# A change to a kernel

A Trainium2 kernel in raw Bass for eight cores. Each change is traced through the code before it is run; then its result is given, and at the end why.

## The inputs

From the reference program:

~~~python
kernel_name = 'mk_macaron_d2_jaxref_r8_dd94d2'
~~~

The reference program's inputs, by name, type and shape, before any split over the cores:

~~~text
L0_attn_x_bld: float32 [16, 512, 128]
L0_attn_Wq: float32 [128, 16, 64]
L0_attn_Wkv_down: float32 [128, 32]
L0_attn_Wk_up: float32 [32, 16, 64]
L0_attn_Wv_up: float32 [32, 16, 64]
L0_attn_Wout: float32 [16, 64, 128]
L0_ffn_gate_w: float32 [128, 8]
L0_ffn_gate_b: float32 [8]
L0_ffn_expert_w: float32 [8, 128, 128]
L0_ffn_expert_b: float32 [8, 128]
L1_attn_w_qkv: float32 [128, 3072]
L1_attn_w_out: float32 [1024, 128]
L1_attn_b_out: float32 [128]
L1_attn_w_th: float32 [16, 16]
L1_ffn_prototypes: float32 [32, 128]
L1_ffn_B: float32 [32, 16, 128]
L1_ffn_A: float32 [32, 128, 16]
L1_ffn_bias: float32 [32, 128]
L1_ffn_temp: float32 []
~~~

## The kernel

This version passes the check below. Parts that the changes do not touch are left out, as marked.

~~~python
import concourse.bass as bass
from concourse import mybir
from contextlib import ExitStack
F32 = mybir.dt.float32
BF16 = mybir.dt.bfloat16
F32R = mybir.dt.float32r
ALU = mybir.AluOpType
ACT = mybir.ActivationFunctionType
AX = mybir.AxisListType
P = 128
CORES = 8
NB, L, D = 16 // CORES, 512, 128
NT = L // P
H, HD = 16, 64
HG = 4
NG = H // HG
NC = H // 2
NE = 8
LD = 32
NPROTO, RANK = 32, 16
NR = NPROTO * RANK
QW = 32
NW = L // QW
KW = 65
DL = P // H
EPS = 1e-5
GATE_MIN = 0.1
MASKED = -1e30
BIG = 1e30
def bc(ap, dim, n):
    shape = list(ap.shape)
    return ap.unsqueeze(dim).broadcast_to(shape[:dim] + [n] + shape[dim:])
class Signal:
    def __init__(self, nc, name, per=1):
        self.sem, self.per = nc.alloc_semaphore(name), per
    def at(self, use, k=None):
        return use * self.per + (self.per if k is None else k)
class Chain(Signal):
    def begin(self, use):
        self.count = use * self.per
    def step(self):
        self.count += 1
        return self.count
class Side:
    def __init__(self, stages):
        self.stages, self.plan = stages, []
        self.start([], 1)
    def start(self, plan, slots):
        assert not self.plan
        self.plan, self.length, self.slots, self.slot = list(plan), len(plan), slots, 0
    def run_to(self, left):
        while len(self.plan) > left:
            stage, use, b, t = self.plan.pop(0)
            self.stages[stage](use, b, t)
    def tick(self, n=1):
        self.slot += n
        self.run_to(max(0, self.length - self.length * self.slot // self.slots))
    def finish(self):
        self.run_to(0)
# ... lines 60 to 89 left out
    def pool_rstd(self, pool, u):
        nc, m = self.nc, self.m
        pool.wait_ge(self.stats_done.sem, self.stats_done.at(u))
        nc.gpsimd.tensor_tensor(self.var_eps[:, :], self.var[:, :], m.eps[:, :], ALU.add).then_inc(self.ve_done.sem, 1)
        pool.wait_ge(self.ve_done.sem, self.ve_done.at(u))
        nc.gpsimd.tensor_tensor(self.rstd[:, :], self.var_eps[:, :], m.neg_half[:, :], ALU.pow).then_inc(self.rstd_done.sem, 1)
# ... lines 96 to 105 left out
    def tensor(self, pe, u, bank):
        nc, m = self.nc, self.m
        pe.wait_ge(self.xn_done.sem, self.xn_done.at(u))
        for k in range(NT):
            last = nc.tensor.transpose(bank[:, k * P:(k + 1) * P], self.xn[:, k, :], m.ident[:, :])
        last.then_inc(self.turned.sem, 1)
    def scalar(self, act, u, bank, xnT):
        act.wait_ge(self.turned.sem, self.turned.at(u))
        self.nc.scalar.copy(xnT, bank[:, 0:L]).then_inc(self.out.sem, 1)
class Moe:
    TICKS = 21
    TILE_AT = (10, 14, 16, 18)
    def __init__(self, nc, sb, m):
        self.nc, self.m = nc, m
        self.norm = Norm(nc, sb, m, "moe")
        self.lg = sb("moe_logits", [P, NT, NE])
        self.ex = sb("moe_exp", [P, NT, NE])
        self.small = sb("moe_small", [P, 6, NT])
        self.w = sb("moe_w", [P, NT, 32])
# ... lines 125 to 137 left out
    def mixed(self, use, k):
        return self.mix.at(use, 4 * (k + 1) + (k > 0))
    def vector(self, dve):
# ... lines 141 to 151 left out
        def add_high(use, b, k):
            dve.wait_ge(mix.sem, self.mixed(use, k))
            dve.wait_ge(self.summed.sem, self.summed.at(use, k + 1))
            xk = m.x[:, b * NT + k, :]
            nc.vector.tensor_tensor(xk, xk, self.total[:, k % 2], ALU.add).then_inc(self.done.sem, 1)
        def tick(use, b, t):
# ... lines 158 to 167 left out
            elif t == 6:
                gate.begin(use)
                dve.wait_ge(self.logits.sem, self.logits.at(use))
                nc.vector.tensor_tensor(lg[:, :, :], m.side[1][:, 0:NT * NE].rearrange("p (k e) -> p k e", e=NE),
                                        bc(m.gate_b[:, :], 1, NT), ALU.add).then_inc(gate.sem, 1)
                dve.wait_ge(gate.sem, gate.step())
                nc.vector.tensor_reduce(small[:, 0, :], lg[:, :, :], AX.X, ALU.max).then_inc(gate.sem, 1)
                dve.wait_ge(gate.sem, gate.step())
                nc.vector.tensor_tensor(lg[:, :, :], lg[:, :, :], bc(small[:, 0, :], 2, NE), ALU.subtract).then_inc(self.centred.sem, 1)
            elif t == 8:
                dve.wait_ge(self.e_done.sem, self.e_done.at(use))
# ... lines 179 to 181 left out
                dve.wait_ge(gate.sem, gate.step())
                nc.vector.tensor_tensor(ex[:, :, :], ex[:, :, :], bc(small[:, 2, :], 2, NE), ALU.mult).then_inc(gate.sem, 1)
                dve.wait_ge(gate.sem, gate.step())
                nc.vector.scalar_tensor_tensor(lg[:, :, :], ex[:, :, :], GATE_MIN, ex[:, :, :],
# ... lines 186 to 193 left out
                dve.wait_ge(gate.sem, gate.step())
                nc.vector.scalar_tensor_tensor(w[:, :, 0:NE], lg[:, :, :], 0.5, bc(small[:, 5, :], 2, NE),
                                               ALU.mult, ALU.mult).then_inc(self.w_done.sem, 1)
                mix.begin(use)
                dve.wait_ge(self.w_done.sem, self.w_done.at(use))
            elif t == 12:
                dve.wait_ge(self.bias_ps.sem, self.bias_ps.at(use))
                dve.wait_ge(mix.sem, mix.count)
                xb = m.x[:, b * NT:(b + 1) * NT, :]
                nc.vector.tensor_tensor(xb, xb, m.side[0].rearrange("p (k o) -> p k o", o=D), ALU.add).then_inc(mix.sem, 1)
                mix.step()
            if t in self.TILE_AT:
                add_low(use, b, self.TILE_AT.index(t))
            if t in (14, 16, 18, 20):
                add_high(use, b, (t - 14) // 2)
        return tick
    def scalar(self, act):
        nc, m = self.nc, self.m
        def tick(use, b, t):
            if t == 4:
                self.norm.scalar(act, use, m.side[0], self.xnT[:, :])
            elif t == 7:
                act.wait_ge(self.centred.sem, self.centred.at(use))
                nc.scalar.activation(self.ex[:, :, :], self.lg[:, :, :], ACT.Exp).then_inc(self.e_done.sem, 1)
            elif t == 10:
                act.wait_ge(self.wt_ps.sem, self.wt_ps.at(use))
                nc.scalar.copy(self.wT[:, :], m.side[1][:, 0:P]).then_inc(self.wt_sb.sem, 1)
            elif t in (12, 14, 16, 18):
                k = (t - 12) // 2
                act.wait_ge(self.w_done.sem, self.w_done.at(use))
                act.wait_ge(self.y_high.sem, self.y_high.at(use, k + 1))
                if k >= 2:
                    act.wait_ge(self.summed.sem, self.summed.at(use, k - 1))
                for e in range(4, NE):
                    last = nc.scalar.activation(self.part[:, k % 2, e - 4], m.side[1][:, (e - 4) * D:(e - 3) * D],
                                                ACT.Copy, scale=self.w[:, k, e:e + 1])
                last.then_inc(self.parts.sem, 1)
        return tick
    def pool(self, pool):
        nc = self.nc
        def tick(use, b, t):
            if t == 1:
                self.norm.pool_rstd(pool, use)
            elif t in (13, 15, 17, 19):
                k = (t - 13) // 2
                q = k % 2
                pool.wait_ge(self.parts.sem, self.parts.at(use, k + 1))
                nc.gpsimd.tensor_tensor(self.sum2[:, q], self.part[:, q, 0:2], self.part[:, q, 2:4], ALU.add).then_inc(self.pairs.sem, 1)
                pool.wait_ge(self.pairs.sem, self.pairs.at(use, k + 1))
                if k >= 2:
                    pool.wait_ge(self.done.sem, self.done.at(use, k - 1))
                nc.gpsimd.tensor_tensor(self.total[:, q], self.sum2[:, q, 0], self.sum2[:, q, 1], ALU.add).then_inc(self.summed.sem, 1)
        return tick
    def tensor(self, pe):
        nc, m, norm = self.nc, self.m, self.norm
        def experts(k, half, signal):
            nc.tensor.matmul(m.side[half], self.xnT[:, k * P:(k + 1) * P], m.expert_w[:, half * L:(half + 1) * L],
                             start=True, stop=True).then_inc(signal.sem, 1)
        def tick(use, b, t):
            if t == 3:
                if use in m.side_free_for_moe:
                    pe.wait_ge(*m.side_free_for_moe[use])
                norm.tensor(pe, use, m.side[0])
            elif t == 5:
                pe.wait_ge(norm.out.sem, norm.out.at(use))
                for k in range(NT):
                    last = nc.tensor.matmul(m.side[1][:, k * NE:(k + 1) * NE], self.xnT[:, k * P:(k + 1) * P],
                                            m.gate_w[:, :], start=True, stop=True)
                last.then_inc(self.logits.sem, 1)
            elif t == 9:
                pe.wait_ge(self.w_done.sem, self.w_done.at(use))
                nc.tensor.transpose(m.side[1][:, 0:P], self.w[:, :, :].rearrange("p k e -> p (k e)"),
                                    m.ident[:, :]).then_inc(self.wt_ps.sem, 1)
                experts(0, 0, self.y_low)
            elif t == 11:
                pe.wait_ge(self.wt_sb.sem, self.wt_sb.at(use))
                experts(0, 1, self.y_high)
                pe.wait_ge(self.mix.sem, self.mixed(use, 0))
                nc.tensor.matmul(m.side[0], self.wT[:, :], m.expert_b[:, :, :].rearrange("p k o -> p (k o)"),
                                 start=True, stop=True).then_inc(self.bias_ps.sem, 1)
            elif t in (13, 15, 17):
                k = (t - 11) // 2
                pe.wait_ge(self.mix.sem, self.mixed(use, k - 1) + (k == 1))
                experts(k, 0, self.y_low)
                pe.wait_ge(self.parts.sem, self.parts.at(use, k))
                experts(k, 1, self.y_high)
        return tick
class Proto:
    TICKS = 25
    LAST = 2 * NB - 1
    def __init__(self, nc, sb, m):
        self.nc, self.m = nc, m
        self.norm = Norm(nc, sb, m, "proto")
        t = lambda name: sb("proto_" + name, [P, NT, NPROTO])
        self.squares_out = sb("proto_squares_out", [P, NT, D])
        self.x2 = sb("proto_x2", [P, NT])
        self.d2, self.eq, self.rest, self.key = t("d2"), t("eq"), t("rest"), t("key")
        self.first, self.second, self.w = t("first"), t("second"), t("w")
        self.dist = sb("proto_dist", [P, 2, NT])
        self.small = sb("proto_small", [P, 10, NT])
        self.wT = sb("proto_wT", [P, P])
        self.hw = sb("proto_hw", [P, 2, NPROTO, RANK])
        self.hwT = sb("proto_hwT", [P, NR // P, L])
        self.xnT = sb("proto_xnT", [P, L])
        s = lambda name, per=1: Signal(nc, "proto_" + name, per)
        self.cross, self.sq, self.pair_done, self.dist_done = s("cross_products"), s("xn_squares"), s("two_smallest"), s("distances")
        self.gap, self.e_done, self.w_done = s("distance_gap"), s("second_exp"), s("weights")
        self.wt_ps, self.wt_sb = s("weightsT"), s("weightsT_copied")
        self.h, self.hw_done, self.ht, self.ht_sb = s("down", NT), s("down_weighted", NT), s("downT", NT), s("downT_copied", NT)
        self.o, self.done = s("up"), s("x_added")
        self.near = Chain(nc, "proto_distance_steps", 3)
        self.top = Chain(nc, "proto_nearest_steps", 16)
    def down_bank(self, use, k):
        return self.m.main[k] if use == self.LAST else self.m.side[0]
    def turn_bank(self, use, k):
        return self.m.main[NT + k % 2] if use == self.LAST else self.m.side[1]
    def vector(self, dve):
        nc, m, norm = self.nc, self.m, self.norm
        d2, eq, key, first, second, small, top, near = self.d2, self.eq, self.key, self.first, self.second, self.small, self.top, self.near
        def smallest(value, onehot, at, done):
            v, kmax = small[:, at, :], small[:, at + 1, :]
            nc.vector.tensor_reduce(v, value, AX.X, ALU.min).then_inc(top.sem, 1)
            dve.wait_ge(top.sem, top.step())
            nc.vector.tensor_tensor(eq[:, :, :], value, bc(v, 2, NPROTO), ALU.is_equal).then_inc(top.sem, 1)
            dve.wait_ge(top.sem, top.step())
            nc.vector.tensor_tensor(key[:, :, :], eq[:, :, :], bc(m.rank_back[:, :], 1, NT), ALU.mult).then_inc(top.sem, 1)
            dve.wait_ge(top.sem, top.step())
            nc.vector.tensor_reduce(kmax, key[:, :, :], AX.X, ALU.max).then_inc(top.sem, 1)
            dve.wait_ge(top.sem, top.step())
            nc.vector.tensor_tensor(onehot, key[:, :, :], bc(kmax, 2, NPROTO), ALU.is_equal).then_inc(done.sem, 1)
        def weigh(use, k):
            dve.wait_ge(self.h.sem, self.h.at(use, k + 1))
            if k >= 2:
                dve.wait_ge(self.ht.sem, self.ht.at(use, k - 1))
            nc.vector.tensor_tensor(self.hw[:, k % 2], self.down_bank(use, k).rearrange("p (n r) -> p n r", r=RANK),
                                    bc(self.w[:, k, :], 2, RANK), ALU.mult).then_inc(self.hw_done.sem, 1)
        def tick(use, b, t):
            if t == 0:
                if use:
                    dve.wait_ge(self.done.sem, self.done.at(use - 1))
                dve.wait_ge(*m.x_for_proto[use])
                norm.vector_stats(dve, use, b)
            elif t == 2:
                norm.vector_apply(dve, use, b)
            elif t == 6:
                near.begin(use)
                dve.wait_ge(self.cross.sem, self.cross.at(use))
                nc.vector.scalar_tensor_tensor(d2[:, :, :], m.side[1][:, 0:P].rearrange("p (k n) -> p k n", n=NPROTO),
                                               -2.0, bc(m.proto_sq[:, :], 1, NT), ALU.mult, ALU.add).then_inc(near.sem, 1)
                dve.wait_ge(near.sem, near.step())
                dve.wait_ge(self.sq.sem, self.sq.at(use))
                nc.vector.tensor_tensor(d2[:, :, :], d2[:, :, :], bc(self.x2[:, :], 2, NPROTO), ALU.add).then_inc(near.sem, 1)
                dve.wait_ge(near.sem, near.step())
# ... lines 347 to 406 left out
    def pool(self, pool):
        nc, m = self.nc, self.m
        def tick(use, b, t):
            if t == 1:
                self.norm.pool_rstd(pool, use)
            elif t == 9:
                pool.wait_ge(self.pair_done.sem, self.pair_done.at(use))
                nc.gpsimd.tensor_tensor(self.dist[:, :, :], self.small[:, 0:3:2, :], m.half[:, :, :], ALU.pow).then_inc(self.dist_done.sem, 1)
        return tick
    def tensor(self, pe):
        nc, m, norm = self.nc, self.m, self.norm
        def down(use, k):
            if k and use != self.LAST:
                pe.wait_ge(self.hw_done.sem, self.hw_done.at(use, k))
            nc.tensor.matmul(self.down_bank(use, k), self.xnT[:, k * P:(k + 1) * P], m.BT[:, :, :].rearrange("p c r -> p (c r)"),
                             start=True, stop=True).then_inc(self.h.sem, 1)
# ... lines 423 to 433 left out
        def up(use, k):
            pe.wait_ge(self.ht_sb.sem, self.ht_sb.at(use, k + 1))
            for q in range(NR // P):
                last = nc.tensor.matmul(m.side[0][:, k * D:(k + 1) * D], self.hwT[:, q, k * P:(k + 1) * P], m.AT[:, q, :],
                                        start=False, stop=(k == NT - 1 and q == NR // P - 1), skip_group_check=True)
            if k == NT - 1:
                last.then_inc(self.o.sem, 1)
# ... lines 441 to 472 left out
class Fold:
    TICKS = 7
    def __init__(self, nc, sb, m):
# ... lines 476 to 482 left out
        self.per_g = nc.dram_tensor("products_per_g", [H, D, D], F32, kind="Internal").ap()
        self.per_h = nc.dram_tensor("products_per_h", [H, D, D], F32, kind="Internal").ap()
# ... lines 485 to 507 left out
        def mix(n):
            if n:
                pe.wait_ge(self.copied.sem, n)
            nc.tensor.matmul(m.side[(n + 1) % 2], m.kron[:, :, :].rearrange("p h l -> p (h l)"),
                             m.rows[:, n * L:(n + 1) * L], start=True, stop=True).then_inc(self.products.sem, 1)
# ... lines 513 to 528 left out
        def copy_mixed(n):
            act.wait_ge(self.products.sem, n + 2)
            nc.scalar.copy(m.fold_buf[:, n * L:(n + 1) * L], m.side[(n + 1) % 2]).then_inc(self.copied.sem, 1)
# ... lines 532 to 543 left out
    def pool(self, pool):
        return lambda use, b, t: None
    def sync(self, sp):
        m = self.m
        sp.dma_start(self.per_g.rearrange("g d o -> d g o"), m.fold_buf[:, :].rearrange("p (g o) -> p g o", o=D)).then_inc(self.rows_out.sem, 16)
        sp.wait_ge(self.rows_out.sem, 16)
        sp.dma_start(m.rows[:, :], self.per_g.rearrange("g (l e) o -> (g l) (e o)", l=DL)).then_inc(self.rows_in.sem, 16)
        sp.wait_ge(self.rows_in.sem, 16)
        sp.wait_ge(self.copied.sem, 5)
        sp.dma_start(self.per_h.rearrange("h (l e) o -> (h l) (e o)", l=DL), m.fold_buf[:, :]).then_inc(self.m1_out.sem, 16)
        sp.wait_ge(self.m1_out.sem, 16)
        sp.dma_start(m.M1[:, :, :], self.per_h.rearrange("h d o -> d h o")).then_inc(self.m1_in.sem, 16)
        sp.wait_ge(self.m1_in.sem, 16)
class Latent:
    NU = NT * NG
    UNITS = NB * NU
    STEPS = UNITS + 5
    NPJ = H + 2
    NORM_STEP = 9
    PROLOGUE = 5 + 2 + HG
# ... lines 564 to 578 left out
    def allocate(self, sb):
# ... lines 580 to 589 left out
        self.zT = sb("latent_zT", [P, NB, NT, NG, P])
        self.psS, self.psJ, self.psZ = self.m.main[0:2], self.m.main[2:5], self.m.main[5][:, 0:P]
    def unit(self, u):
        return u // self.NU, u % NT, u % self.NU // NT
    def halves(self, u):
        before = sum(1 + (v % NT >= 2) for v in range(u))
        n = (self.unit(u)[1] + 1) * P
        return before, [(0, n)] if n <= 2 * P else [(0, 2 * P), (2 * P, n)]
    def turns(self, u):
        return [("turn", u, k) for k in range(self.unit(u)[1] + 1)] if 0 <= u < self.UNITS else []
    def projections(self, step):
        group, i = step // NT + 1, step % NT
        if step >= self.UNITS - NT:
            return []
        b, g = divmod(group, NG)
        jobs = ([[0], [1, 2], [3], [4, 5]] if g == 0 else [[2 + g * HG + j] for j in range(HG)])[i]
        return [("proj", b, n) for n in jobs]
    def outs(self, u):
        return [("out", self.unit(u)[0], self.unit(u)[1])] if 0 <= u < self.UNITS and self.unit(u)[2] == NG - 1 else []
    def by_dve(self, job):
        qb, k = self.unit(job[1])[1], job[2]
        return (qb == 3 and k in (1, 3)) or (qb == 2 and k == 1)
    def bank(self, job):
        return self.psJ[self.jobs.index(job) % 3]
    def turned_through(self, u):
        return sum(j[1] <= u for j in self.turn_jobs)
    def copies(self, dve, n):
        return sum(self.by_dve(j) == dve for j in self.turn_jobs[:n])
# ... lines 618 to 640 left out
        def maximum(u, j):
            if u >= self.UNITS:
                return
            dve.wait_ge(self.scores.sem, self.scores.at(u, j + 1))
            nc.vector.tensor_reduce(self.nmax[:, u % 2, j:j + 1], self.psS[(u * HG + j) % 2][:, 0:(self.unit(u)[1] + 1) * P],
                                    AX.X, ALU.max, negate=True).then_inc(self.mx.sem, 1)
        def invert(u):
            if 0 <= u < self.UNITS:
                dve.wait_ge(self.exp.sem, self.exp.at(u))
                nc.vector.reciprocal(self.rinv[:, u % 4, :], self.rsum[:, u % 4, :]).then_inc(self.inv.sem, 1)
        def copy_back(jobs):
            for job in jobs:
                if self.by_dve(job):
                    _, u, k = job
                    dve.wait_ge(self.turned.sem, self.turn_jobs.index(job) + 1)
                    nc.vector.tensor_copy(self.pT[:, u % 2, k, :], self.bank(job)).then_inc(self.back[True].sem, 1)
        def add(outs):
            for job in outs:
                _, b, qb = job
                dve.wait_ge(self.o.sem, self.o.at(b, qb + 1))
                xq = m.x[:, b * NT + qb, :]
                nc.vector.tensor_tensor(xq, xq, self.bank(job)[:, 0:D], ALU.add).then_inc(self.added.sem, 1)
# ... lines 663 to 696 left out
        def raise_(b, n):
            if n != 1:
                act.wait_ge(self.proj.sem, self.proj.at(b, n + 1))
                nc.scalar.copy(self.qS[:, (n - 2) % (2 * HG), :] if n else self.latS[:, b, :],
                               self.bank(("proj", b, n))).then_inc(self.high.sem, 1)
# ... lines 702 to 710 left out
        def copy_back(jobs):
            for job in jobs:
                if not self.by_dve(job):
                    _, u, k = job
                    act.wait_ge(self.turned.sem, self.turn_jobs.index(job) + 1)
                    nc.scalar.copy(self.pT[:, u % 2, k, :], self.bank(job)).then_inc(self.back[False].sem, 1)
        def copy_z(u):
            if 0 <= u < self.UNITS:
                b, qb, g = self.unit(u)
                act.wait_ge(self.z.sem, self.z.at(u))
                nc.scalar.copy(self.zT[:, b, qb, g, :], self.psZ).then_inc(self.z_sb.sem, 1)
# ... lines 722 to 749 left out
        def normalise(u):
            if 0 <= u < self.UNITS:
                pool.wait_ge(self.inv.sem, self.inv.at(u))
                for start, end in self.halves(u)[1]:
                    pu = self.p[:, u % 4, :, start:end]
                    nc.gpsimd.tensor_tensor(pu, pu, bc(self.rinv[:, u % 4, :], 2, end - start), ALU.mult).then_inc(self.normed.sem, 1)
# ... lines 756 to 769 left out
        def take(job):
            n, planned = next(taken)
            assert planned == job, (planned, job)
            if n >= 3:
                pe.wait_ge(*self.freed(self.jobs[n - 3]))
            return self.psJ[n % 3]
        def turn_norm(b):
            norm.tensor(pe, b, take(("norm", b, 0)))
# ... lines 778 to 857 left out
class Local:
    NBK, WB = L // P, P // QW
    NPJ = H + NG
# ... lines 861 to 873 left out
    def allocate(self, sb):
# ... lines 875 to 885 left out
        self.rinv = sb("local_rinv", [P, 2, H])
        self.psS, self.psP, self.psZ = self.m.main[0:2], self.m.main[2:4], self.m.main[4:6]
    def xnT_of(self, b):
        return self.xnT[:, b % 2, QW - 1:QW - 1 + L]
    def copy_projection(self, copy, b, n):
        if n < H:
            return copy(self.qT[:, n, :], self.psZ[n % 2][:, :])
        w = (n - H) * self.WB
        return copy(self.xwin[:, b % 2, w:w + self.WB, :], self.psZ[n % 2][0:KW, :].rearrange("k (w d) -> k w d", d=D))
# ... lines 895 to 919 left out
        def windows(b):
            dve.wait_ge(norm.out.sem, norm.out.at(b))
            xnT, kwin = self.xnT[:, b % 2], self.kwin[:, b % 2]
            nc.vector.tensor_copy(kwin[:, :, 0:QW], xnT[:, 0:L].rearrange("p (w k) -> p w k", k=QW))
            nc.vector.tensor_copy(kwin[:, :, QW:2 * QW], xnT[:, QW:QW + L].rearrange("p (w k) -> p w k", k=QW))
            nc.vector.tensor_copy(kwin[:, :, 2 * QW:KW], bc(xnT[:, QW - 1:QW], 1, NW)).then_inc(self.keys.sem, 1)
        def projection(b, n):
            dve.wait_ge(self.proj.sem, self.proj.at(b, n + 1))
            self.copy_projection(nc.vector.tensor_copy, b, n).then_inc(self.proj_dve.sem, 1)
            side.tick()
        def maximum(b, u):
            bk, g = divmod(u, NG)
            dve.wait_ge(self.scores.sem, self.scores.at(b, u + 1))
            nc.vector.tensor_reduce(self.nmax[:, bk % 2, g * HG:(g + 1) * HG],
                                    self.psS[u % 2][:, 0:HG * KW].rearrange("p (h k) -> p h k", k=KW),
                                    AX.X, ALU.max, negate=True).then_inc(self.mx.sem, 1)
        def invert(b, u):
            bk, g = divmod(u, NG)
            dve.wait_ge(self.exp.sem, self.exp.at(b, u + 1))
            hs = slice(g * HG, (g + 1) * HG)
            nc.vector.reciprocal(self.rinv[:, bk % 2, hs], self.rsum[:, bk % 2, hs]).then_inc(self.inv.sem, 1)
        def copy_z(b, n):
            dve.wait_ge(self.z.sem, self.z.at(b, n + 1))
            nc.vector.tensor_copy(self.zT[:, :, n * QW:(n + 1) * QW], self.psZ[1][:, :].rearrange("p (h q) -> p h q", q=QW)).then_inc(self.z_dve.sem, 1)
        def copy_back(b, u):
            bk, g = divmod(u, NG)
            dve.wait_ge(self.turned.sem, self.turned.at(b, u + 1))
            nc.vector.tensor_copy(self.pT[:, bk % 2, g * HG:(g + 1) * HG, :],
                                  self.psP[1][0:KW, :].rearrange("k (h q) -> k h q", q=P)).then_inc(self.back_dve.sem, 1)
# ... lines 949 to 1025 left out
        def projection(b, n):
            act.wait_ge(self.proj.sem, self.proj.at(b, n + 1))
            self.copy_projection(nc.scalar.copy, b, n).then_inc(self.proj_act.sem, 1)
            side.tick()
# ... lines 1030 to 1037 left out
        def copy_z(b, n):
            act.wait_ge(self.z.sem, self.z.at(b, n + 1))
            nc.scalar.copy(self.zT[:, :, n * QW:(n + 1) * QW], self.psZ[0][:, :].rearrange("p (h q) -> p h q", q=QW)).then_inc(self.z_act.sem, 1)
        def copy_back(b, u):
            bk, g = divmod(u, NG)
            act.wait_ge(self.turned.sem, self.turned.at(b, u + 1))
            nc.scalar.copy(self.pT[:, bk % 2, g * HG:(g + 1) * HG, :],
                           self.psP[0][0:KW, :].rearrange("k (h q) -> k h q", q=P)).then_inc(self.back_act.sem, 1)
# ... lines 1046 to 1166 left out
        for g in range(NG):
            turn(0, g)
        for b in range(NB):
            for bk in range(1, self.NBK):
                u, w = bk * NG, (bk - 1) * self.WB
                score(b, u)
                side.tick()
                if bk > 1:
                    turn(b, u - 1)
                side.tick()
                score(b, u + 1)
                side.tick()
                attend(b, w)
                side.tick()
                score(b, u + 2)
                side.tick()
                attend(b, w + 1)
                side.tick()
                score(b, u + 3)
                side.tick()
                attend(b, w + 2)
                side.tick()
                turn(b, u)
                side.tick()
                attend(b, w + 3)
                side.tick()
                turn(b, u + 1)
                side.tick()
                turn(b, u + 2)
                side.tick()
            more = b + 1 < NB
            pe.wait_ge(self.z_dve.sem, self.z_dve.at(b, 6))
            if more:
                side.finish()
                norm.tensor(pe, b + 1, self.psZ[1])
                pe.wait_ge(norm.out.sem, norm.out.at(b + 1))
            pe.wait_ge(self.z_act.sem, self.z_act.at(b, 6))
            if more:
                project(b + 1, 0)
                project(b + 1, 1)
            turn(b, H - 1)
            if more:
                for n in range(2, self.NPJ):
                    project(b + 1, n)
            for g in range(NG):
                if more:
                    score(b + 1, g)
                attend(b, NW - self.WB + g)
            if more:
                pe.wait_ge(self.back_act.sem, self.back_act.at(b))
                pe.wait_ge(self.back_dve.sem, self.back_dve.at(b))
                turn(b + 1, 0)
                turn(b + 1, 1)
            pe.wait_ge(self.z_act.sem, self.z_act.at(b))
            nc.tensor.matmul(self.psZ[0][:, 0:2], m.M_first[:, :], self.xnT[:, b % 2, QW - 1:QW + 1], start=True, stop=True).then_inc(self.first.sem, 1)
            pe.wait_ge(self.z_dve.sem, self.z_dve.at(b))
            for h in range(H):
                last = nc.tensor.matmul(self.psZ[1][:, :], m.M1[:, h, :], self.zT[:, h, :], start=(h == 0), stop=(h == H - 1))
            last.then_inc(self.o.sem, 1)
            if more:
                turn(b + 1, 2)
                turn(b + 1, 3)
            pe.wait_ge(self.o_sb.sem, self.o_sb.at(b))
            for k in range(NT):
                last = nc.tensor.transpose(self.psZ[1][:, k * D:(k + 1) * D], self.ot[:, k * P:(k + 1) * P], m.ident[:, :])
            last.then_inc(self.oT.sem, 1)
            side.finish()
            side.start(m.after_local[b], self.SLOTS1)
        side.finish()
def prepare(nc, m, a, sb, side_of):
    sem = lambda name: nc.alloc_semaphore("prep_" + name)
    cleared, filled, ident_ready = sem("cleared"), sem("filled"), sem("ident_ready")
    causal_ready, rows_cleared, window_steps, masks_ready = sem("masks_causal"), sem("masks_cleared"), sem("window_steps"), sem("masks_ready")
    made, copied = sem("made"), sem("copied")
    first_loaded, bias_loaded = sem("first_weights_loaded"), sem("biases_loaded")
    latent_loaded, proto_loaded, local_loaded = sem("latent_weights_loaded"), sem("proto_weights_loaded"), sem("local_weights_loaded")
    wqkv = sb("wqkv", [P, 3, NC, P])
    wo1 = sb("wo1", [P, NC, D])
    wo0 = sb("wo0", [P, NC, D])
    wq0 = sb("wq0", [P, NC, P])
    wku = sb("wku", [LD, NC, P])
    wvu = sb("wvu", [LD, NC, P])
    Bn = sb("Bn", [P, NR // P, P])
    An = sb("An", [P, NR])
    protos = sb("protos", [NPROTO, P])
    T1 = sb("T1", [P, 3, NC, P])
    T0q = sb("T0q", [P, NC, P])
    T0k = sb("T0k", [P, NC, LD])
    T0v = sb("T0v", [P, NC, LD])
    causal = sb("causal32", [P, P])
    window = sb("window32", [P, 2, HG, KW])
    back = sb("rank_int", [P, NPROTO], mybir.dt.int32)
    first_loads = [
        (m.gate_w[:, :], a["gate_w"]),
        (m.gate_b[:, :], a["gate_b"].partition_broadcast(P)),
        (m.expert_w[:, :].rearrange("d (e o) -> d e o", o=D), a["expert_w"].rearrange("e d o -> d e o")),
    ]
    latent_loads = [
        (wq0[:, :, :].rearrange("p c n -> p (c n)"), a["Wq0"].rearrange("d h k -> d (h k)")),
        (wku[:, :, :].rearrange("p c n -> p (c n)"), a["Wk_up"].rearrange("d h k -> d (h k)")),
        (wvu[:, :, :].rearrange("p c n -> p (c n)"), a["Wv_up"].rearrange("d h k -> d (h k)")),
        (wo0[:, :, :], a["Wout0"].rearrange("h k o -> (h k) o").rearrange("(c p) o -> p c o", p=P)),
        (m.Wdown[:, :].rearrange("d (r c) -> d r c", c=LD), bc(a["Wkv_down"], 1, HG)),
    ]
    proto_loads = [
        (protos[:, :], a["prototypes"]),
        (Bn[:, :, :], a["Bf"].rearrange("n r i -> (n r) i").rearrange("(c p) i -> p c i", p=P)),
        (An[:, :].rearrange("o (n r) -> o n r", r=RANK), a["Af"].rearrange("n o r -> o n r")),
        (m.temp[:, 0:1], a["temp"].partition_broadcast(P)),
    ]
    local_loads = [(wqkv[:, w, :, :].rearrange("p c n -> p (c n)"), a["w_qkv"][:, w * H * HD:(w + 1) * H * HD]) for w in range(3)]
    local_loads += [
        (wo1[:, :, :], a["w_out"].rearrange("(c p) o -> p c o", p=P)),
        (m.b_out[:, :], a["b_out"].rearrange("(o u) -> o u", u=1)),
    ]
    local_loads += [(m.th_rows[g * DL:(g + 1) * DL, :], a["w_th"][g].partition_broadcast(DL)) for g in range(H)]
    all_latent, all_proto, all_local = ((s, 16 * len(x)) for s, x in
                                        ((latent_loaded, latent_loads), (proto_loaded, proto_loads), (local_loaded, local_loads)))
    transposes = [(T0q[:, q:q + 4, :], [wq0[:, c, :] for c in range(q, q + 4)], all_latent) for q in (0, 4)]
    transposes += [(T0k[:, :, :], [wku[:, c, :] for c in range(NC)], all_latent),
                   (T0v[:, :, :], [wvu[:, c, :] for c in range(NC)], all_latent),
                   (m.protoT[:, :], [protos[:, :]], all_proto),
                   (m.BT[:, :, :], [Bn[:, c, :] for c in range(NR // P)], all_proto),
                   (m.AT[:, :, :], [An[:, c * P:(c + 1) * P] for c in range(NR // P)], all_proto)]
    n_latent = 4
    first_local = len(transposes)
    transposes += [(T1[:, w, q:q + 4, :], [wqkv[:, w, c, :] for c in range(q, q + 4)], all_local) for w in range(3) for q in (0, 4)]
    banks, moe_ticks = m.main, len(m.first_side)
    halves = [(s, q) for s in range(2) for q in (0, 4)]
    with nc.Block() as block:
        @block.sync
        def _(sp):
            x_view = lambda b: a["x_in"][b].rearrange("(k p) d -> p k d", p=P)
            sp.dma_start(m.x[:, 0:NT, :], x_view(0)).then_inc(m.x_loaded[0], 16)
            for dst, src in first_loads:
                sp.dma_start(dst, src).then_inc(first_loaded, 16)
            for dst, src in latent_loads:
                sp.dma_start(dst, src).then_inc(latent_loaded, 16)
            for dst, src in proto_loads:
                sp.dma_start(dst, src).then_inc(proto_loaded, 16)
            sp.wait_ge(cleared, 2)
            for k in range(NT):
                sp.dma_start(m.expert_b[32 * k:32 * k + NE, k, :], a["expert_b"]).then_inc(bias_loaded, 16)
            for b in range(1, NB):
                sp.dma_start(m.x[:, b * NT:(b + 1) * NT, :], x_view(b)).then_inc(m.x_loaded[b], 16)
            for dst, src in local_loads:
                sp.dma_start(dst, src).then_inc(local_loaded, 16)
            for k in range(NT):
                sp.dma_start(m.proto_b[32 * k:32 * k + NPROTO, k, :], a["bias1"]).then_inc(bias_loaded, 16)
            sp.wait_ge(bias_loaded, 2 * NT * 16)
            for s, n in (all_latent, all_proto, all_local, *((x, 16) for x in m.x_loaded)):
                sp.wait_ge(s, n)
        @block.gpsimd
        def _(pool):
            side = side_of("pool", pool)
            side.start(m.first_side, moe_ticks)
            for tile, value in ((m.ident[:, :], 0.0), (m.neg_half[:, :], -0.5), (m.eps[:, :], EPS),
                                (m.half[:, :, :], 0.5), (m.ones[:, :], 1.0)):
                nc.gpsimd.memset(tile, value).then_inc(filled, 1)
            nc.gpsimd.memset(m.expert_b[:, :, :], 0.0).then_inc(cleared, 1)
            nc.gpsimd.memset(m.proto_b[:, :, :], 0.0).then_inc(cleared, 1)
            pool.wait_ge(filled, 5)
            nc.gpsimd.affine_select(out=m.ident[:, :], in_=m.ident[:, :], compare_op=ALU.not_equal, fill=1.0,
                                    base=0, pattern=[[-1, P]], channel_multiplier=1).then_inc(ident_ready, 1)
            side.tick(2)
            nc.gpsimd.memset(causal[:, :], 0.0).then_inc(rows_cleared, 1)
            nc.gpsimd.memset(window[:, :, :, :], 0.0).then_inc(rows_cleared, 1)
            nc.gpsimd.iota(back[:, :], pattern=[[-1, NPROTO]], base=NPROTO, channel_multiplier=0).then_inc(rows_cleared, 1)
            pool.wait_ge(rows_cleared, 3)
            nc.gpsimd.affine_select(out=causal[:, :], in_=causal[:, :], compare_op=ALU.is_ge, fill=MASKED,
                                    base=0, pattern=[[-1, P]], channel_multiplier=1).then_inc(causal_ready, 1)
            for j in range(P // QW):
                q = slice(j * QW, (j + 1) * QW)
                own = window[q, :, :, QW:2 * QW].rearrange("p a h k -> p (a h) k")
                nc.gpsimd.affine_select(out=own, in_=own, compare_op=ALU.is_ge, fill=MASKED,
                                        base=0, pattern=[[0, 2 * HG], [-1, QW]], channel_multiplier=1).then_inc(window_steps, 1)
                pool.wait_ge(window_steps, 1 + 2 * j)
                top = window[q, :, :, 0:16].rearrange("p a h k -> p (a h) k")
                nc.gpsimd.affine_select(out=top, in_=top, compare_op=ALU.is_ge, fill=MASKED,
                                        base=15, pattern=[[0, 2 * HG], [0, 16]], channel_multiplier=-1).then_inc(window_steps, 1)
                pool.wait_ge(window_steps, 2 + 2 * j)
            nc.gpsimd.memset(window[0:QW, 0, :, 0:QW], MASKED).then_inc(window_steps, 1)
            pool.wait_ge(window_steps, 1 + 2 * (P // QW))
            pool.wait_ge(causal_ready, 1)
            pool.wait_ge(ident_ready, 1)
            nc.gpsimd.tensor_copy(m.causal[:, :], causal[:, :]).then_inc(masks_ready, 1)
            nc.gpsimd.tensor_copy(m.window[:, :, :, :], window[:, :, :, :]).then_inc(masks_ready, 1)
            nc.gpsimd.tensor_copy(m.identb[:, :], m.ident[:, :]).then_inc(masks_ready, 1)
            nc.gpsimd.tensor_copy(m.rank_back[:, :], back[:, :]).then_inc(masks_ready, 1)
            side.finish()
        @block.vector
        def _(dve):
            side = side_of("vector", dve)
            side.start(m.first_side, moe_ticks)
            side.tick(6)
            dve.wait_ge(first_loaded, 16 * len(first_loads))
            side.finish()
        @block.scalar
        def _(act):
            side = side_of("scalar", act)
            side.start(m.first_side, moe_ticks)
            count = 0
            def next_bank():
                nonlocal count
                act.wait_ge(made, count + 1)
                count += 1
                return banks[(count - 1) % len(banks)]
            def copy_transposes(groups):
                for dst, srcs, _ in groups:
                    rows = sum(x.shape[0] for x in srcs)
                    src = next_bank()[:, 0:rows]
                    if len(dst.shape) == 3:
                        src = src.rearrange("p (c n) -> p c n", c=len(srcs))
                    nc.scalar.copy(dst, src).then_inc(copied, 1)
                    side.tick()
            copy_transposes(transposes[:first_local])
            Wqk0 = m.Wqk0[:, :, :].rearrange("p (c s) (r n) -> p c s r n", s=2, n=LD)
            for s in range(2):
                bank = next_bank()
                for r in range(HG):
                    last = nc.scalar.mul(Wqk0[:, :, s, r, :], bank[:, 0:NC * LD].rearrange("p (c n) -> p c n", c=NC), HD ** -0.5)
                last.then_inc(copied, 1)
                side.tick()
            for s in range(2):
                bank = next_bank()
                for j in (s, s + 2):
                    rows = slice(j * LD, (j + 1) * LD)
                    last = nc.scalar.copy(m.Wvo0[rows, :, :], bank[rows, :].rearrange("p (g o) -> p g o", o=D))
                last.then_inc(copied, 1)
                side.tick()
            copy_transposes(transposes[first_local:])
            Wqk1 = m.Wqk1[:, :, :].rearrange("p (c s) n -> p c s n", s=2)
            for s, q in halves:
                nc.scalar.mul(Wqk1[:, q:q + 4, s, :], next_bank().rearrange("p (c n) -> p c n", c=4), HD ** -0.5).then_inc(copied, 1)
                side.tick()
            per_g = m.fold_buf[:, :].rearrange("p (c s o) -> p c s o", s=2, o=D)
            for s, q in halves:
                nc.scalar.copy(per_g[:, q:q + 4, s, :], next_bank().rearrange("p (c o) -> p c o", c=4)).then_inc(copied, 1)
                side.tick()
            nc.scalar.copy(m.M_first[:, :], next_bank()[:, 0:D]).then_inc(copied, 1)
            side.finish()
        @block.tensor
        def _(pe):
            side = side_of("tensor", pe)
            side.start(m.first_side, moe_ticks)
            count = 0
            def next_bank():
                nonlocal count
                if count >= len(banks):
                    pe.wait_ge(copied, count - len(banks) + 1)
                count += 1
                return banks[(count - 1) % len(banks)]
            def transpose(groups):
                for _, srcs, loaded in groups:
                    pe.wait_ge(*loaded)
                    bank, rows = next_bank(), srcs[0].shape[0]
                    for j, src in enumerate(srcs):
                        last = nc.tensor.transpose(bank[:, j * rows:(j + 1) * rows], src, m.ident[0:rows, 0:rows])
                    last.then_inc(made, 1)
                    side.tick()
            pe.wait_ge(ident_ready, 1)
            transpose(transposes[:first_local])
            pe.wait_ge(copied, n_latent)
            for s in range(2):
                k, bank = slice(s * HD, (s + 1) * HD), next_bank()
                for c in range(NC):
                    last = nc.tensor.matmul(bank[:, c * LD:(c + 1) * LD], T0q[k, c, :], T0k[k, c, :], start=True, stop=True)
                last.then_inc(made, 1)
                side.tick()
            for s in range(2):
                k, bank = slice(s * HD, (s + 1) * HD), next_bank()
                for c in range(NC):
                    j, g = (2 * c + s) % HG, (2 * c + s) // HG
                    last = nc.tensor.matmul(bank[j * LD:(j + 1) * LD, g * D:(g + 1) * D], T0v[k, c, :],
                                            wo0[k, c, :], start=True, stop=True)
                last.then_inc(made, 1)
                side.tick()
            transpose(transposes[first_local:])
            pe.wait_ge(copied, len(transposes) + 4)
            for s, q in halves:
                k, bank = slice(s * HD, (s + 1) * HD), next_bank()
                for j in range(4):
                    last = nc.tensor.matmul(bank[:, j * P:(j + 1) * P], T1[k, 0, q + j, :], T1[k, 1, q + j, :], start=True, stop=True)
                last.then_inc(made, 1)
                side.tick()
            for s, q in halves:
                k, bank = slice(s * HD, (s + 1) * HD), next_bank()
                for j in range(4):
                    last = nc.tensor.matmul(bank[:, j * D:(j + 1) * D], T1[k, 2, q + j, :], wo1[k, q + j, :], start=True, stop=True)
                last.then_inc(made, 1)
                side.tick()
            bank = next_bank()
            for c in range(NC):
                last = nc.tensor.matmul(bank[:, 0:D], T1[:, 2, c, :], wo1[:, c, :], start=(c == 0), stop=(c == NC - 1))
            last.then_inc(made, 1)
            side.finish()
def program(nc, x_in, Wq0, Wkv_down, Wk_up, Wv_up, Wout0, gate_w, gate_b, expert_w, expert_b,
            w_qkv, w_out, b_out, w_th, prototypes, Bf, Af, bias1, temp, out):
    inputs = locals()
    stored = nc.alloc_semaphore("stored")
    ctx = ExitStack()
    with ctx:
        class m:
            pass
        def allocator(stack):
            return lambda name, shape, dt=F32: stack.enter_context(nc.sbuf_tensor(name, shape, dt))
        sb = allocator(ctx)
        m.x = sb("x_res", [P, NB * NT, D])
        m.ident = sb("ident", [P, P])
        m.neg_half = sb("neg_half", [P, NT])
        m.eps = sb("eps", [P, NT])
        m.half = sb("half", [P, 2, NT])
        m.gate_w = sb("gate_w", [P, NE])
        m.gate_b = sb("gate_b", [P, NE])
        m.expert_w = sb("expert_w", [P, NE * D])
        m.expert_b = sb("expert_b", [P, NT, D])
        m.rank_back = sb("rank_back", [P, NPROTO])
        m.protoT = sb("protoT", [P, NPROTO])
        m.proto_sq = sb("proto_sq", [P, NPROTO])
        m.proto_b = sb("proto_b", [P, NT, D])
        m.temp = sb("temp", [P, 2])
        m.neg_inv_t = sb("neg_inv_t", [P, 1])
        m.BT = sb("BT", [P, NR // P, P])
        m.AT = sb("AT", [P, NR // P, D])
        m.Wqk0 = sb("Wqk0", [P, H, HG * LD])
        m.Wvo0 = sb("Wvo0", [P, H // HG, D])
        m.Wdown = sb("Wdown", [P, HG * LD])
        m.Wqk1 = sb("Wqk1", [P, H, D])
        m.M1 = sb("M1", [P, H, D])
        m.M_first = sb("M_first", [P, D])
        m.b_out = sb("b_out", [P, 1])
        m.identb = sb("identb", [P, P], BF16)
        m.causal = sb("causal", [P, P], BF16)
        m.window = sb("window", [P, 2, HG, KW], BF16)
        banks = [ctx.enter_context(nc.psum_tensor(f"bank{i}", [P, L], F32))[:, :] for i in range(8)]
        m.main, m.side = banks[0:6], banks[6:8]
        m.x_loaded = [nc.alloc_semaphore(f"x{b}_loaded") for b in range(NB)]
        m.moe, m.proto = moe, proto = Moe(nc, sb, m), Proto(nc, sb, m)
        fold, latent, local = Fold(nc, sb, m), Latent(nc, m), Local(nc, m)
        m.x_for_moe = [(m.x_loaded[0], 16), (m.x_loaded[1], 16), (latent.added.sem, latent.added.at(0)), (latent.added.sem, latent.added.at(1))]
        m.x_for_proto = [(moe.done.sem, moe.done.at(2)), (moe.done.sem, moe.done.at(3)),
                         (local.added.sem, local.added.at(0)), (local.added.sem, local.added.at(1))]
        m.side_free_for_fold = (moe.done.sem, moe.done.at(1))
        m.side_free_for_moe = {2: (fold.copied.sem, 5)}
        def ticks(name, stage, use, b):
            return [(name, use, b, t) for t in range(stage.TICKS)]
        m.first_side = ticks("moe", moe, 0, 0)
        beside_latent0 = ticks("moe", moe, 1, 1) + ticks("fold", fold, 0, 0)
        beside_latent1 = ticks("moe", moe, 2, 0) + ticks("proto", proto, 0, 0)
        beside_local0 = ticks("moe", moe, 3, 1) + ticks("proto", proto, 1, 1)
        m.after_local = [ticks("proto", proto, 2 + b, b) for b in range(NB)]
        SWITCH = latent.NU + 5
        FIRST_STEPS = latent.NORM_STEP
        def side_steps(side, s):
            if s == SWITCH:
                side.finish()
                side.start(beside_latent1, 4 * (latent.STEPS - SWITCH))
        m.side_steps = side_steps
        def side_of(engine, eng):
            programs = {"vector": lambda x: x.vector(eng), "scalar": lambda x: x.scalar(eng),
                        "pool": lambda x: x.pool(eng), "tensor": lambda x: x.tensor(eng)}[engine]
            return Side({"moe": programs(moe), "proto": programs(proto), "fold": programs(fold)})
        with ExitStack() as fold_stack:
            fsb = allocator(fold_stack)
            m.ones = fsb("ones", [P, P])
            m.fold_buf = fsb("fold_buf", [P, H * D])
            m.rows = fsb("rows", [P, H * D])
            m.th_rows = fsb("th_rows", [P, H])
            m.row_mask = fsb("row_mask", [P, DL])
            m.kron = fsb("kron", [P, H, DL])
            m.proto2 = fsb("proto2", [P, NPROTO])
            with ExitStack() as stack:
                prepare(nc, m, inputs, allocator(stack), side_of)
            nc.all_engine_barrier()
            with ExitStack() as stack:
                latent.allocate(allocator(stack))
                with nc.Block() as block:
                    @block.sync
                    def _(sp):
                        fold.sync(sp)
                    @block.gpsimd
                    def _(pool):
                        side = side_of("pool", pool)
                        side.start(beside_latent0, latent.PROLOGUE + 4 * FIRST_STEPS)
                        latent.pool(pool, side)
                    @block.vector
                    def _(dve):
                        side = side_of("vector", dve)
                        side.start(beside_latent0, latent.PROLOGUE + 4 * FIRST_STEPS)
                        latent.vector(dve, side)
                    @block.scalar
                    def _(act):
                        side = side_of("scalar", act)
                        side.start(beside_latent0, latent.PROLOGUE + 4 * FIRST_STEPS)
                        latent.scalar(act, side)
                    @block.tensor
                    def _(pe):
                        side = side_of("tensor", pe)
                        side.start(beside_latent0, latent.PROLOGUE + 4 * FIRST_STEPS)
                        latent.tensor(pe, side)
        nc.all_engine_barrier()
        with ExitStack() as stack:
            local.allocate(allocator(stack))
            with nc.Block() as block:
                @block.sync
                def _(sp):
                    for b in range(NB):
                        sp.wait_ge(proto.done.sem, proto.done.at(2 + b))
                        sp.dma_start(out[b].rearrange("(k p) d -> p k d", p=P), m.x[:, b * NT:(b + 1) * NT, :]).then_inc(stored, 16)
                    sp.wait_ge(stored, 16 * NB)
                @block.gpsimd
                def _(pool):
                    side = side_of("pool", pool)
                    side.start(beside_local0, local.SLOTS0)
                    local.pool(pool, side)
                @block.vector
                def _(dve):
                    side = side_of("vector", dve)
                    side.start(beside_local0, local.SLOTS0)
                    local.vector(dve, side)
                @block.scalar
                def _(act):
                    side = side_of("scalar", act)
                    side.start(beside_local0, local.SLOTS0)
                    local.scalar(act, side)
                @block.tensor
                def _(pe):
                    side = side_of("tensor", pe)
                    side.start(beside_local0, local.SLOTS0)
                    local.tensor(pe, side)
_INS = ['L0_attn_x_bld', 'L0_attn_Wq', 'L0_attn_Wkv_down', 'L0_attn_Wk_up', 'L0_attn_Wv_up', 'L0_attn_Wout',
        'L0_ffn_gate_w', 'L0_ffn_gate_b', 'L0_ffn_expert_w', 'L0_ffn_expert_b', 'L1_attn_w_qkv', 'L1_attn_w_out',
        'L1_attn_b_out', 'L1_attn_w_th', 'L1_ffn_prototypes', 'L1_ffn_B', 'L1_ffn_A', 'L1_ffn_bias', 'L1_ffn_temp']
def kernel(**inputs):
# ... lines 1601 to 1604 left out
    for name in _INS:
# ... lines 1606 to 1614 left out
        args.append(nc.dram_tensor(f"in_{name}", shape, mybir.dt.from_np(a.dtype), kind="ExternalInput").ap())
    out = nc.dram_tensor("out", (NB, L, D), F32, kind="ExternalOutput").ap()
# ... lines 1617 to 1621 left out
~~~

## The check

Each version is built for the chip and then run in the instruction-level simulator with its race detector on. The run must end, and the outputs must be finite and agree with the reference within bounds. A version can fail by a data race, a semaphore race, a deadlock, NaN or inf, wrong values, a read of memory that it has not written, or a refusal by the build. The simulator fills memory that was never written with NaN and refuses most reads of bytes that still belong to an earlier tile.

## Change 1, to the kernel above

~~~diff
--- before.py
+++ after.py
@@ -269,6 +269,8 @@
                 pe.wait_ge(self.wt_sb.sem, self.wt_sb.at(use))
                 experts(0, 1, self.y_high)
                 pe.wait_ge(self.mix.sem, self.mixed(use, 0))
+                if use == 0:
+                    pe.wait_ge(m.expert_b_loaded, NT * 16)
                 nc.tensor.matmul(m.side[0], self.wT[:, :], m.expert_b[:, :, :].rearrange("p k o -> p (k o)"),
                                  start=True, stop=True).then_inc(self.bias_ps.sem, 1)
             elif t in (13, 15, 17):
@@ -1238,7 +1240,7 @@
     cleared, filled, ident_ready = sem("cleared"), sem("filled"), sem("ident_ready")
     causal_ready, rows_cleared, window_steps, masks_ready = sem("masks_causal"), sem("masks_cleared"), sem("window_steps"), sem("masks_ready")
     made, copied = sem("made"), sem("copied")
-    first_loaded, bias_loaded = sem("first_weights_loaded"), sem("biases_loaded")
+    first_loaded, bias_loaded = sem("first_weights_loaded"), sem("proto_bias_loaded")
     latent_loaded, proto_loaded, local_loaded = sem("latent_weights_loaded"), sem("proto_weights_loaded"), sem("local_weights_loaded")
     wqkv = sb("wqkv", [P, 3, NC, P])
     wo1 = sb("wo1", [P, NC, D])
@@ -1291,7 +1293,7 @@
     n_latent = 4
     first_local = len(transposes)
     transposes += [(T1[:, w, q:q + 4, :], [wqkv[:, w, c, :] for c in range(q, q + 4)], all_local) for w in range(3) for q in (0, 4)]
-    banks, moe_ticks = m.main, len(m.first_side)
+    banks, moe_ticks, before_local = m.main, len(m.first_side), first_local + 4
     halves = [(s, q) for s in range(2) for q in (0, 4)]
     with nc.Block() as block:
         @block.sync
@@ -1306,14 +1308,15 @@
                 sp.dma_start(dst, src).then_inc(proto_loaded, 16)
             sp.wait_ge(cleared, 2)
             for k in range(NT):
-                sp.dma_start(m.expert_b[32 * k:32 * k + NE, k, :], a["expert_b"]).then_inc(bias_loaded, 16)
+                sp.dma_start(m.expert_b[32 * k:32 * k + NE, k, :], a["expert_b"]).then_inc(m.expert_b_loaded, 16)
             for b in range(1, NB):
                 sp.dma_start(m.x[:, b * NT:(b + 1) * NT, :], x_view(b)).then_inc(m.x_loaded[b], 16)
             for dst, src in local_loads:
                 sp.dma_start(dst, src).then_inc(local_loaded, 16)
             for k in range(NT):
                 sp.dma_start(m.proto_b[32 * k:32 * k + NPROTO, k, :], a["bias1"]).then_inc(bias_loaded, 16)
-            sp.wait_ge(bias_loaded, 2 * NT * 16)
+            sp.wait_ge(m.expert_b_loaded, NT * 16)
+            sp.wait_ge(bias_loaded, NT * 16)
             for s, n in (all_latent, all_proto, all_local, *((x, 16) for x in m.x_loaded)):
                 sp.wait_ge(s, n)
         @block.gpsimd
@@ -1364,7 +1367,7 @@
         @block.scalar
         def _(act):
             side = side_of("scalar", act)
-            side.start(m.first_side, moe_ticks)
+            side.start(m.first_side, before_local)
             count = 0
             def next_bank():
                 nonlocal count
@@ -1408,7 +1411,7 @@
         @block.tensor
         def _(pe):
             side = side_of("tensor", pe)
-            side.start(m.first_side, moe_ticks)
+            side.start(m.first_side, before_local)
             count = 0
             def next_bank():
                 nonlocal count
@@ -1500,6 +1503,7 @@
         m.window = sb("window", [P, 2, HG, KW], BF16)
         banks = [ctx.enter_context(nc.psum_tensor(f"bank{i}", [P, L], F32))[:, :] for i in range(8)]
         m.main, m.side = banks[0:6], banks[6:8]
+        m.expert_b_loaded = nc.alloc_semaphore("expert_bias_loaded")
         m.x_loaded = [nc.alloc_semaphore(f"x{b}_loaded") for b in range(NB)]
         m.moe, m.proto = moe, proto = Moe(nc, sb, m), Proto(nc, sb, m)
         fold, latent, local = Fold(nc, sb, m), Latent(nc, m), Local(nc, m)
~~~

### Trace

1. The diff, hunk by hunk.
- `Moe.tensor`, t == 11: for use 0, PE gains `wait_ge(m.expert_b_loaded, NT * 16)` = 64 before the bias matmul into `m.side[0]`.
- The prep semaphore `bias_loaded` is renamed `proto_bias_loaded`.
- `before_local = first_local + 4` is defined.
- SP: the four `expert_b` DMAs now increment `m.expert_b_loaded`, and the final wait for 128 becomes two waits for 64.
- ACT and PE: `side.start(m.first_side, before_local)` replaces 21 slots. DVE and Pool keep `moe_ticks`.
- `program`: the new semaphore is allocated.

2. Slots. `transposes` holds 2 + 1 + 1 + 3 = 7 entries when `first_local` is taken, so `before_local` = 11. The plan has 21 ticks, and `run_to(max(0, 21 - 21*slot//11))` leaves these executed counts: slot 1: 1, 2: 3, 3: 5, 4: 7, 5: 9, 6: 11, 7: 13, 8: 15, 9: 17, 10: 19, 11: 21. PE and ACT call `side.tick()` 7 + 2 + 2 = 11 times before the local transposes, so the whole plan is done there. Later ticks make the length difference negative, `max(0, …)` gives 0, and the plan is already empty. The final `finish()` does nothing.

3. Lost waits. Formerly t == 11 ran at slot 12, after `transpose(transposes[first_local:])` had waited `all_local`. Now it runs at slot 7, before that wait. What did the old wait cover? The bias matmul reads `m.expert_b`. SP issues its loads before `local_loads`, and only that position stood behind the old read. Now PE waits for 64 on a semaphore with exactly four increments of 16. Only the full total meets it, so all four loads have landed and no partial count from another DMA can intrude.

4. Are the zero rows of `expert_b` ordered too? Pool does `memset(m.expert_b…)…then_inc(cleared, 1)`, and SP does `wait_ge(cleared, 2)`, which is the total of both memsets, before issuing the loads. PE's wait therefore covers memset and loads. All 128 partitions are written.

5. `expert_w` is read by `experts(0, 0, …)` at t == 9, now slot 5 executes t = 7, 8 and slot 6 executes t = 9, 10. PE waits `w_done` first. DVE produces it at t = 8, and DVE runs only t = 0..5 in `side.tick(6)` (21*6//21 = 6), then waits `first_loaded` for 48. So `w_done` carries the loads of `gate_w`, `gate_b` and `expert_w`. `gate_b`, used on DVE at t = 6, lies behind the same wait.

6. `gate_w` is read by PE at t == 5. PE waits `norm.out`, whose chain is ACT t = 4, PE t = 3, DVE t = 2. All of these precede DVE's `first_loaded` wait. Which line then covers the load? Old position: slot 6, after transposes 0 to 5, hence after `all_latent` and `all_proto`. New position: slot 4, after transposes 0 to 3, hence after `latent_loaded` ≥ 80 only. SP issues first loads, then latent, then proto, on one queue. By the Trainium skill's DMA page, completion of a later DMA does not prove an earlier one landed, so neither position is a strict proof on the chip.

7. Does step 6 expose a new race? The removed wait is `proto_loaded`. It counts other DMAs of the same SP queue and never counted `first_loads`. No other semaphore on the old path reaches `first_loaded` before t = 5: `ident_ready` comes from Pool, and `copied` is first waited for the seventh bank (count 6), after slot 6. The kernel was accepted with this dependence inferred only from later DMAs of the queue, and the same kind of inference now uses the latent loads, also later than `gate_w`. In time, five latent loads must complete, plus four groups of transposes and the norm chain, while `gate_w` is the second DMA issued. A small residual risk remains.

8. Identity and x. PE starts with `wait_ge(ident_ready, 1)`, and ticks 3 and 9 come later. The line where DVE's stats wait for x is among those left out, but DVE's schedule is unchanged, and PE reads `xn` through `xn_done`.

9. Can PE and ACT lock? ACT slot 7 runs t = 11, 12. At t = 12 it waits `y_high` 1, produced by PE t = 11 in PE slot 7. PE slot 8 runs t = 13, 14 and waits `parts` 1 from ACT t = 12. ACT slot 8 at t = 14 needs `y_high` 2 from PE t = 13. PE slot 9 at t = 15 needs `parts` 2 from ACT t = 14. PE slot 10 at t = 17 needs `parts` 3 from ACT t = 16 in slot 9, which needs `y_high` 3 from PE t = 15 and `summed` 1 from Pool. ACT t = 18, in slot 10, takes `y_high` 4 from PE t = 17. Each wait points to a smaller t and a slot no later.

10. The prep work between those ticks: ACT slot s waits `made` ≥ s, which PE increments before its own slot-s ticks. PE group n (from the seventh) waits `copied` ≥ n − 6, requiring ACT through slot n − 7 only. `pe.wait_ge(copied, n_latent)` comes after PE slot 7 and needs ACT through slot 3. ACT's tick 10, in slot 6, needs PE's t = 9, in PE slot 6. No cycle appears.

11. DVE and Pool partners. DVE runs freely after `first_loaded`. Its t = 12 waits `bias_ps`, from PE t = 11, which needs `mixed(0, 0)` = 4 `mix` steps. The `add_low` body is left out, but its tick is t = 10, below 11, with DVE ordering unchanged. Pool runs t = 0, 1 at `tick(2)` and t = 13.. at `finish()`, after masks that wait only on Pool increments. The new PE wait depends on SP and on `cleared`, which Pool signals before its first side tick. SP waits on neither PE nor ACT.

12. PSUM. Moe works in banks 6 and 7 and prep cycles through `m.main`, banks 0 to 5. Bringing ticks nearer to prep groups shares no bank. Within `m.side[0]`, the bias matmul still follows `mixed(use, 0)`, and within `m.side[1]`, `wt_sb` precedes `experts(0, 1, …)`. Moving t = 11 forward removes no wait between these.

13. Names and later uses. `m.expert_b_loaded` is allocated before `Moe` and `prepare`. The other reader of `bias_loaded` at its old total is changed: `proto_b` gives 4 × 16 = 64. SP's two waits precede the Block's end and `all_engine_barrier()`, so uses 1 to 3 of `expert_b` and the proto uses of `proto_b` are covered. One more semaphore and no SBUF is added.

14. Forecast. The riskiest newly early read is `m.expert_b` at slot 7, closed by `pe.wait_ge(m.expert_b_loaded, NT * 16)`. The `gate_w` read of step 6 is weaker, though it rests on the same queue inference as before. Arithmetic is unchanged and no wait cycle was found, so a pass is expected, with a data race as the remaining danger.

Verdict before the run: it passes the check (chance of passing: 88 in 100).

### Result

The version passed the check. It also gave the right result on a Trainium2 chip.

## Why change 1 passed

A near version failed with a data race:

~~~text
RaceCondition: Single-core race (core 0)
READ(expert_b) without proper synchronization with prior op WRITE(expert_b) that updates prep_biases_loaded to 16, but this READ only waited on prep_biases_loaded >= 0. The prior op is SDMA packets on HWDGE queue of SP (qSPDynamicHW) engines 0,1,2,3,4,5,6,7 (#13 on engine 0).
Prior Instruction I-60 :  SP DMACopy out=[dt.float32@expert_b_set:[[512, 8], [1, 128]]] in=[dt.float32@in_L0_ffn_expert_b_set:[[128, 8], [1, 128]]] queue=qSPDynamicHW mode=Copy oob_is_err=True cce_op=AluOpType.bypass single_packet=False ant_dge_precooked=True  update:S[prep_biases_loaded]+=16
[cut]
~~~

From that version to this one:

~~~diff
--- before.py
+++ after.py
@@ -270,4 +270,6 @@
                 experts(0, 1, self.y_high)
                 pe.wait_ge(self.mix.sem, self.mixed(use, 0))
+                if use == 0:
+                    pe.wait_ge(m.expert_b_loaded, NT * 16)
                 nc.tensor.matmul(m.side[0], self.wT[:, :], m.expert_b[:, :, :].rearrange("p k o -> p (k o)"),
                                  start=True, stop=True).then_inc(self.bias_ps.sem, 1)
@@ -1239,5 +1241,5 @@
     causal_ready, rows_cleared, window_steps, masks_ready = sem("masks_causal"), sem("masks_cleared"), sem("window_steps"), sem("masks_ready")
     made, copied = sem("made"), sem("copied")
-    first_loaded, bias_loaded = sem("first_weights_loaded"), sem("biases_loaded")
+    first_loaded, bias_loaded = sem("first_weights_loaded"), sem("proto_bias_loaded")
     latent_loaded, proto_loaded, local_loaded = sem("latent_weights_loaded"), sem("proto_weights_loaded"), sem("local_weights_loaded")
     wqkv = sb("wqkv", [P, 3, NC, P])
@@ -1307,5 +1309,5 @@
             sp.wait_ge(cleared, 2)
             for k in range(NT):
-                sp.dma_start(m.expert_b[32 * k:32 * k + NE, k, :], a["expert_b"]).then_inc(bias_loaded, 16)
+                sp.dma_start(m.expert_b[32 * k:32 * k + NE, k, :], a["expert_b"]).then_inc(m.expert_b_loaded, 16)
             for b in range(1, NB):
                 sp.dma_start(m.x[:, b * NT:(b + 1) * NT, :], x_view(b)).then_inc(m.x_loaded[b], 16)
@@ -1314,5 +1316,6 @@
             for k in range(NT):
                 sp.dma_start(m.proto_b[32 * k:32 * k + NPROTO, k, :], a["bias1"]).then_inc(bias_loaded, 16)
-            sp.wait_ge(bias_loaded, 2 * NT * 16)
+            sp.wait_ge(m.expert_b_loaded, NT * 16)
+            sp.wait_ge(bias_loaded, NT * 16)
             for s, n in (all_latent, all_proto, all_local, *((x, 16) for x in m.x_loaded)):
                 sp.wait_ge(s, n)
@@ -1501,4 +1504,5 @@
         banks = [ctx.enter_context(nc.psum_tensor(f"bank{i}", [P, L], F32))[:, :] for i in range(8)]
         m.main, m.side = banks[0:6], banks[6:8]
+        m.expert_b_loaded = nc.alloc_semaphore("expert_bias_loaded")
         m.x_loaded = [nc.alloc_semaphore(f"x{b}_loaded") for b in range(NB)]
         m.moe, m.proto = moe, proto = Moe(nc, sb, m), Proto(nc, sb, m)
~~~

The easiest place to break is the bias matmul at `t == 11`, which reads `m.expert_b`. With 21 slots it ran in slot 12, after the first local transpose had waited for `all_local`. Those loads are issued after the `expert_b` loads on the same queue. With `before_local` = 11 slots it runs in slot 7. By then PE has waited only for `all_latent` and `all_proto` and, through DVE's `w_done`, for `first_loaded` and `m.x_loaded[0]`. All of these loads are issued before `expert_b`.

The near version made that early read with no wait for the bias load. Its message names READ(expert_b) against I-60, which updates `prep_biases_loaded` to 16, while the read "only waited on prep_biases_loaded >= 0". The copy is one of the four 8-row bias loads, on engines 0 to 7.

This version closes it with `pe.wait_ge(m.expert_b_loaded, NT * 16)`. Exactly four loads add 16 each to that semaphore, so 64 means all four have landed. Each load follows `sp.wait_ge(cleared, 2)`, so the memset is covered too. The `proto_b` loads count elsewhere and cannot fill this total. SP still waits for both totals of 64.

The deciding rule is in the Trainium skill's DMA page: the full semaphore count of a DMA shows that its data landed, and each increment also lands after every earlier write of its SDMA engine. Full counts of loads issued before `expert_b` therefore say nothing about it. The message shows that the checker found no wait that covered the read; the kernel before the change passed on the later `all_local` wait. The version also gave the right result on the chip.

The trace in hindsight. The forecast was right. Steps 2 to 4 decided it: slot 7, the lost `all_local` wait, and the new wait for 64. The slot counts, the 80 for the latent loads and the `copied` thresholds recount correctly.

Step 6 is false in "completion of a later DMA does not prove an earlier one landed, so neither position is a strict proof on the chip". A semaphore increment lands after every earlier write of its SDMA engine. The latent loads have 128 or 32 rows, hence k = 16, so their full 80 covers the earlier `gate_w` load on all engines. Step 7's "small residual risk remains" falls with it, and so does step 14's "The `gate_w` read of step 6 is weaker".

Step 11 leaned on the left-out `add_low`. The passing run found no deadlock there.

To carry over. When work interleaved with another instruction stream is moved earlier, list which loads were covered only by that stream's waits. Give each such load that the remaining waits do not cover, directly or through a later load of the same queue on all its engines, a wait, for instance for its own full count on a semaphore that no later load can fill.
